# A change to a kernel

A Trainium2 kernel in Tile for eight cores. Each change is traced through the code before it is run; then its result is given, and at the end why.

## The inputs

From the reference program:

~~~python
kernel_name = 'mk_adj_resnorm_d4_adj_r2_f84c0d'
~~~

The reference program's inputs, by name, type and shape, before any split over the cores:

~~~text
x: bfloat16 [4096, 128]
adj: bfloat16 [4096, 4096]
L0_gnn_w_global: bfloat16 [1]
L0_gnn_w_local: bfloat16 [4096]
L0_gnn_W_agg: bfloat16 [128, 128]
L1_gnn_H_v: bfloat16 [128, 1]
L2_gnn_W1: bfloat16 [128, 16]
L2_gnn_W2: bfloat16 [16, 128, 128]
L2_gnn_b: bfloat16 [16, 128]
L3_gnn_W: bfloat16 [128, 128]
L3_gnn_b: bfloat16 [128]
~~~

## The kernel

This version passes the check below.

~~~python
import concourse.bass as bass
from concourse import mybir
from concourse.masks import make_identity
AF = mybir.ActivationFunctionType
OP = mybir.AluOpType
AX = mybir.AxisListType
ET = mybir.EngineType
BF = mybir.dt.bfloat16
F32 = mybir.dt.float32
I32 = mybir.dt.int32
EPS = 1e-5
RING = ("core_a", "core_b", "hbm")
SUM_LO, SUM_HI = 0.007, 8000.0
POOL_MUL = ((0, 2, 4), (6, 7))
SPLIT_Z = (0, 1, 2, 3, 4)
GATHER = "R p q f -> S p R q f"
def input_shard_spec():
    return {"adj": (RING, None), "L0_gnn_w_local": (RING,)}
def kernel(tc, ins, outs):
    nc = tc.nc
    pid = nc.sync.partition_id()
    with tc.sbuf_pool(name="const", bufs=1) as cp, tc.sbuf_pool(name="work", bufs=1) as wk, \
            tc.psum_pool(name="psum", bufs=1) as pp:
        with tc.manual_schedule():
            body(tc, nc, pid, ins, outs, cp, wk, pp)
def body(tc, nc, pid, ins, outs, cp, wk, pp):
    x, adj, out = ins["x"], ins["adj"], outs[0]
    act, dve, pool, pe, sp = nc.scalar, nc.vector, nc.gpsimd, nc.tensor, nc.sync
    A = cp.tile([128, 8, 4, 512], BF, name="A")
    AT = cp.tile([128, 32, 512], BF, name="AT")
    MK = cp.tile([128, 2, 32, 256], BF, name="MK")
    ZE = cp.tile([128, 2, 32, 256], BF, name="ZE")
    xs = cp.tile([128, 16, 2, 128], BF, name="xs")
    xo = cp.tile([128, 4, 128], BF, name="xo")
    sc_all = cp.tile([128, 2, 8, 2], F32, name="sc_all")
    x1_all = cp.tile([128, 2, 8, 2, 129], BF, name="x1_all")
    z_all = cp.tile([128, 2, 8, 2, 129], BF, name="z_all")
    def as_rows(t):
        return t[:].rearrange("p h r q f -> p (h r q f)")[:, 0:4096].rearrange(
            "p (h r q f) -> p h r q f", h=2, r=8, q=2)
    x3_all, o_all = as_rows(x1_all), as_rows(z_all)
    scf32 = ZE[:, 1].rearrange("p t i -> p (t i)").bitcast(F32)
    base = scf32[:, 2048:2560].rearrange("p (b f) -> p b f", b=4)
    sB = scf32[:, 2560:3072]
    wagg = cp.tile([128, 128], BF, name="wagg")
    w1 = cp.tile([128, 16], BF, name="w1")
    w2 = cp.tile([128, 16, 128], BF, name="w2")
    b2 = cp.tile([16, 128], BF, name="b2")
    w3 = cp.tile([128, 128], BF, name="w3")
    hb = cp.tile([128, 128], BF, name="hb")
    b3 = cp.tile([128, 128], BF, name="b3")
    wl = cp.tile([128, 4], BF, name="wl")
    wg = cp.tile([128, 1], BF, name="wg")
    def bank(i, shape, dt, name):
        return pp.tile(shape, dt, name=name, tag=f"b{i}")
    def blocks(h):
        return (2 * h, 2 * h + 1)
    def cols(h):
        return slice(256 * h, 256 * h + 256)
    xr = x.rearrange("(u p q) f -> p u q f", u=16, q=2)
    ar = adj.rearrange("(h p q) j -> p h q j", h=2, q=2)
    def load_a(r):
        for h in range(2):
            eng = act if h and r == 0 else sp
            eng.dma_start(out=A[:, r, 2 * h:2 * h + 2], in_=ar[:, h, :, 512 * r:512 * r + 512])
    def load_x(u0, u1):
        sp.dma_start(out=xs[:, u0:u1], in_=xr[:, u0:u1])
    load_a(0)
    act.preload_act_table_set("natural_log_exp_and_others")
    load_a(1)
    load_x(0, 4)
    load_a(2)
    load_x(4, 8)
    load_a(3)
    load_x(8, 12)
    sp.dma_start(out=wl[:].rearrange("p (h q) -> p h q", h=2),
                 in_=ins["L0_gnn_w_local"].rearrange("(h p q) -> p h q", h=2, q=2))
    sp.dma_start(out=wg[:], in_=ins["L0_gnn_w_global"][:].partition_broadcast(128))
    load_a(4)
    load_a(5)
    load_x(12, 16)
    load_a(6)
    load_a(7)
    sp.dma_start(out=xo[:].rearrange("p (h q) f -> p h q f", h=2),
                 in_=x[bass.ds(pid * 512, 512), :].rearrange("(h p q) f -> p h q f", h=2, q=2))
    sp.dma_start(out=wagg[:], in_=ins["L0_gnn_W_agg"][:, :])
    sp.dma_start(out=hb[:], in_=ins["L1_gnn_H_v"][:, :].rearrange("f o -> (o f)").partition_broadcast(128))
    sp.dma_start(out=w3[:], in_=ins["L3_gnn_W"][:, :])
    sp.dma_start(out=w1[:], in_=ins["L2_gnn_W1"][:, :])
    sp.dma_start(out=b2[:], in_=ins["L2_gnn_b"][:, :])
    sp.dma_start(out=b3[:], in_=ins["L3_gnn_b"][:].partition_broadcast(128))
    sp.dma_start(out=w2[:], in_=ins["L2_gnn_W2"].rearrange("k c f -> c k f"))
    idb = cp.tile([128, 128], BF, name="idb")
    idf = cp.tile([128, 128], F32, name="idf")
    ones = cp.tile([128, 128], F32, name="ones")
    ones_b = cp.tile([128, 1], BF, name="ones_b")
    epst = cp.tile([128, 1], F32, name="epst")
    x1b = wk.tile([128, 4, 129], BF, name="x1b")
    zb = wk.tile([128, 4, 129], BF, name="zb")
    dve.memset(ZE[:, 0, 0:2], 0.0)
    dve.memset(ones[:], 1.0)
    dve.memset(epst[:], EPS)
    make_identity(nc, idb[:])
    make_identity(nc, idf[:])
    pool.memset(ones_b[:], 1.0)
    pool.memset(x1b[:, :, 128:129], 1.0)
    pool.memset(zb[:, :, 128:129], 1.0)
    def keep_clock(n, i, src, w=128):
        warm = bank(i, [128, 512], F32, "warm")
        for k in range(n * 512 // w):
            c = slice(w * k % 512, w * k % 512 + w)
            pe.matmul(warm[:, c], lhsT=src[:, 0:128], rhs=src[:, c], start=True, stop=True, skip_group_check=True)
    keep_clock(7, 1, ZE[:, 0, 0:2, :].rearrange("p t i -> p (t i)"))
    with tc.collective(replica_groups=[list(range(8))], sems=11,
                       shared_outs=[sc_all[:], x1_all[:], z_all[:]]) as cc:
        sems = iter(cc.sems)
        def send(dst, src, pat=GATHER):
            sem = next(sems)
            inc = cc.remote_dma_broadcast_einops(dst, src, remote_sem=sem, repeat=pat)
            return lambda: cc.wait_inc(sem, inc, acquire=[dst])
        def ln_stats(y, bs, name):
            n = len(bs)
            st = wk.tile([128, n, 6], F32, name=name + "st")
            mv = wk.tile([128, n, 2], F32, name=name + "mv")
            rs = wk.tile([128, n], F32, name=name + "rs")
            nm = wk.tile([128, n], F32, name=name + "nm")
            for i, b in enumerate(bs):
                dve.bn_stats(st[:, i], y[:, b])
            for i in range(n):
                dve.bn_aggr(mv[:, i], st[:, i])
            return mv, rs, nm
        def ln_rstd(mv, rs):
            act.activation(rs[:], mv[:, :, 1], AF.Ln, bias=epst[:, 0:1])
            act.activation(rs[:], rs[:], AF.Exp, scale=-0.5)
        def ln_shift(mv, rs, nm):
            dve.scalar_tensor_tensor(nm[:], mv[:, :, 0], -1.0, rs[:], OP.mult, OP.mult)
        def ln_apply(dst, y, bs, rs, nm, engines):
            for i, b in enumerate(bs):
                e = engines[i]
                if e == "a":
                    act.activation(dst(b), y[:, b], AF.Identity, scale=rs[:, i:i + 1], bias=nm[:, i:i + 1])
                else:
                    eng = dve if e == "v" else pool
                    eng.tensor_scalar(dst(b), y[:, b], rs[:, i:i + 1], nm[:, i:i + 1], OP.mult, OP.add)
        sg = wk.tile([128, 5], F32, name="sg")
        s = wk.tile([128, 4], F32, name="s")
        s2 = wk.tile([128, 4], F32, name="s2")
        hc = wk.tile([128, 128], F32, name="hc")
        hm = wk.tile([128, 1], F32, name="hm")
        gb = wk.tile([128, 512], BF, name="gb")
        w3T = wk.tile([128, 128], BF, name="w3T")
        y = wk.tile([128, 4, 128], F32, name="y")
        g_ps = [bank(i, [128, 256], F32, f"g{i}") for i in (0, 3)]
        def slots(u):
            t = 16 * (u % 2) + 2 * (u // 2)
            return slice(t, t + 2)
        def transposes(u):
            p = bank(4 + u % 4, [128, 2, 4, 128], BF, "tp")
            for b in range(4):
                for q in range(2):
                    pe.transpose(p[:, q, b, :], A[:, u // 2, b, 256 * (u % 2) + q:256 * (u % 2) + 256:2], idb[:])
            dst = AT[:, slots(u)].rearrange("p k (b i) -> p k b i", b=4)
            if u in (1, 4, 7, 10, 13, 15):
                dve.tensor_copy(dst, p[:])
            else:
                act.copy(dst, p[:])
        def layer0(u, h):
            for q in range(2):
                pe.matmul(g_ps[h][:], lhsT=xs[:, u, q, :], rhs=AT[:, slots(u)][:, q, cols(h)],
                          start=(u == 0 and q == 0), stop=(u == 15 and q == 1))
        def mask(u, eng=dve, halves=(0, 1)):
            grp = slots(u).start // 4
            for h in halves:
                mk, at = MK[:, h, slots(u)], AT[:, slots(u), cols(h)]
                if grp in POOL_MUL[h]:
                    if eng is dve:
                        eng.tensor_scalar(mk, at, 0.0, None, OP.not_equal)
                    else:
                        eng.tensor_scalar(mk, at, 0.0, 0.0, OP.is_equal, OP.is_equal)
                else:
                    eng.tensor_scalar(mk, at, 0.0, -1.0, OP.is_equal, OP.mult)
        for u in range(16):
            if u == 15:
                mask(13)
            transposes(u)
            if u >= 2:
                layer0(u - 2, 0)
                layer0(u - 2, 1)
            if 2 <= u <= 14:
                mask(u - 2)
            if u == 9:
                dve.tensor_scalar(sg[:, 0:4], wl[:], -1.0, 87.0, OP.mult, OP.min)
                dve.tensor_scalar(sg[:, 4:5], wg[:], -1.0, 87.0, OP.mult, OP.min)
            if u == 10:
                act.activation(sg[:], sg[:], AF.Exp)
            if u == 11:
                dve.tensor_scalar(sg[:], sg[:], 1.0, None, OP.add)
                dve.reciprocal(sg[:], sg[:])
                dve.tensor_scalar(s[:], sg[:, 0:4], sg[:, 4:5], None, OP.mult)
                dve.tensor_scalar(s2[:], s[:], -1.0, 2.0, OP.mult, OP.add)
            if u == 13:
                ps = bank(1, [128, 512], F32, "ps")
                for b in range(4):
                    pe.transpose(ps[:, 128 * b:128 * b + 128], s[:, b:b + 1].to_broadcast([128, 128]), idf[:])
            if u == 14:
                act.copy(sB, ps[:])
        for b in range(4):
            pool.tensor_scalar(base[:, b], xo[:, b], s2[:, b:b + 1], 0.0, OP.mult, OP.add)
        for h in range(2):
            layer0(14, h)
            layer0(15, h)
        mask(14, pool, (0,))
        mask(15, pool, (0,))
        x1f = wk.tile([128, 4, 128], F32, name="x1f")
        sco = wk.tile([128, 4], F32, name="sco")
        junk = wk.tile([128, 4, 128], BF, name="junk")
        sraw = wk.tile([128, 4], F32, name="sraw")
        pa = [bank(1 + h, [128, 2, 128], F32, f"pa{h}") for h in range(2)]
        scf = sc_all[:].rearrange("p h r q -> p (h r q)")
        def gate(h):
            dve.tensor_tensor(gb[:, cols(h)], g_ps[h][:], sB[:, cols(h)], OP.mult)
            for q in range(2):
                b = 2 * h + q
                pe.matmul(pa[h][:, q], lhsT=gb[:, b * 128:(b + 1) * 128], rhs=wagg[:],
                          start=(q == 0), stop=True, skip_group_check=True)
        def stats0(h):
            dve.scalar_tensor_tensor(y[:, 2 * h:2 * h + 2], pa[h][:], 0.0, base[:, 2 * h:2 * h + 2], OP.max, OP.add)
            return ln_stats(y, blocks(h), f"l0{h}")
        def scores(h, rs):
            for b in blocks(h):
                dve.tensor_tensor_reduce(junk[:, b], y[:, b], hc[:], 1.0, 0.0, OP.mult, OP.add, sraw[:, b:b + 1])
            dve.tensor_tensor(sco[:, 2 * h:2 * h + 2], sraw[:, 2 * h:2 * h + 2], rs[:], OP.mult)
            return send(sc_all[:, h], sco[:, 2 * h:2 * h + 2], "R p q -> S p R q")
        def rows1(h, mv, rs, nm, engines):
            ln_shift(mv, rs, nm)
            ln_apply(lambda b: x1b[:, b, 0:128], y, blocks(h), rs, nm, engines)
            return send(x1_all[:, h], x1b[:, 2 * h:2 * h + 2])
        def logits(h, g):
            for t in range(4 * g, 4 * g + 4):
                at = AT[:, t].rearrange("p (h i) -> p h i", h=2)
                if g in SPLIT_Z:
                    dve.tensor_scalar(ZE[:, h, t], at[:, h], scf[:, t:t + 1], 60.0, OP.mult, OP.min)
                elif h == 0:
                    dve.tensor_scalar(ZE[:, :, t], at, scf[:, t:t + 1], 60.0, OP.mult, OP.min)
        def exps(h, g):
            ze = ZE[:, h, 4 * g:4 * g + 4]
            act.activation(ze, ze, AF.Exp)
        def mul_mask(h, g):
            ze = ZE[:, h, 4 * g:4 * g + 4]
            pool.tensor_tensor(ze, ze, MK[:, h, 4 * g:4 * g + 4], OP.mult)
        gate(0)
        gate(1)
        dve.tensor_reduce(hm[:], hb[:], AX.X, OP.add)
        dve.tensor_scalar(hm[:], hm[:], 1.0 / 128, None, OP.mult)
        dve.tensor_scalar(hc[:], hb[:], hm[:, 0:1], None, OP.subtract)
        tw = bank(5, [128, 128], BF, "tw")
        pe.transpose(tw[:], w3[:], idb[:])
        act.copy(w3T[:], tw[:])
        keep_clock(12, 4, AT[:, 0, :])
        keep_clock(7, 4, AT[:, 0, :], 64)
        l0 = ln0 = stats0(0)
        ln_rstd(*ln0[:2])
        w_sc = [scores(0, ln0[1])]
        w_x1 = [rows1(0, *ln0, "va")]
        mask(14, pool, (1,))
        w_sc[0]()
        l1 = ln1 = stats0(1)
        ln_rstd(*ln1[:2])
        for g in range(2):
            logits(0, g)
            exps(0, g)
        w_sc.append(scores(1, ln1[1]))
        w_x1.append(rows1(1, *ln1, "vp"))
        w_x1[0]()
        w_sc[1]()
        w_x1[1]()
        x2b = wk.tile([128, 4, 128], BF, name="x2b")
        x2f = wk.tile([128, 4, 128], F32, name="x2f")
        x3b = wk.tile([128, 4, 128], BF, name="x3b")
        x3f = x1f
        ob = wk.tile([128, 4, 128], BF, name="ob")
        y2 = wk.tile([128, 4, 128], F32, name="y2")
        y3 = y4 = y2
        rec = wk.tile([128, 4], F32, name="rec")
        nT = wk.tile([16, 512], BF, name="nT")
        x2T = wk.tile([128, 512], BF, name="x2T")
        yb = wk.tile([128, 512], BF, name="yb")
        base3 = wk.tile([128, 4, 128], F32, name="base3")
        rsum = wk.tile([128, 4], F32, name="rsum")
        okq = wk.tile([128, 2, 2], BF, name="okq")
        oki = wk.tile([1, 1], I32, name="oki")
        u_sb = wk.tile([128, 4, 4, 256], BF, name="u_sb")
        node = wk.tile([128, 2, 16], BF, name="node")
        nbs = wk.tile([128, 4, 256], BF, name="nbs")
        x1v = x1_all[:].rearrange("p h r q f -> p (h r q) f")
        zv = z_all[:].rearrange("p h r q f -> p (h r q) f")
        x3v = x3_all.rearrange("p h r q f -> p (h r q) f")
        num = [bank(h, [128, 2, 256], F32, f"num{h}") for h in range(2)]
        started = set()
        def attend(src, h, gs, stop=False):
            for g in gs:
                for t in range(4 * g, 4 * g + 4):
                    for q in range(2):
                        pe.matmul(num[h][:, q, 0:129], lhsT=src[:, h, t, 128 * q:128 * q + 128], rhs=x1v[:, t, :],
                                  start=(h not in started), stop=(stop and g == gs[-1] and t % 4 == 3), skip_group_check=True)
                        started.add(h)
        def row_sums(h):
            rc, sm = rec[:, 2 * h:2 * h + 2], num[h][:, :, 128]
            dve.tensor_scalar(rc, sm, 1e-30, None, OP.max)
            dve.tensor_scalar(okq[:, h], sm, SUM_LO, None, OP.is_ge)
            dve.reciprocal(rc, rc)
            dve.scalar_tensor_tensor(okq[:, h], sm, SUM_HI, okq[:, h], OP.is_le, OP.mult)
        def count_ok(h):
            for q in range(2):
                pe.matmul(ck[:], lhsT=ones_b[:], rhs=okq[:, h, q:q + 1],
                          start=(h == 0 and q == 0), stop=(h == 1 and q == 1), skip_group_check=True)
        def residual1(h):
            for q in range(2):
                b = 2 * h + q
                dve.scalar_tensor_tensor(y2[:, b], num[h][:, q, 0:128], rec[:, b:b + 1], x1f[:, b], OP.mult, OP.add)
        def x2_t(h):
            tp = bank(3, [128, 256], BF, "tp2")
            for q in range(2):
                pe.transpose(tp[:, q * 128:(q + 1) * 128], x2b[:, 2 * h + q], idb[:])
            dve.tensor_copy(x2T[:, cols(h)], tp[:])
        def nodes(h):
            nd = bank(3, [128, 2, 16], F32, "nd")
            for q in range(2):
                c = 256 * h + 128 * q
                pe.matmul(nd[:, q], lhsT=x2T[:, c:c + 128], rhs=w1[:], start=(q == 0), stop=True, skip_group_check=True)
            dve.tensor_copy(node[:], nd[:])
        spreads = {}
        def spread(h, g):
            nb = spreads[h, g] = bank(4 + (g if h else g % 3), [128, 4, 256], BF, "nb")
            for i in range(4):
                for q in range(2):
                    pe.transpose(nb[:, i, q * 128:(q + 1) * 128],
                                 node[:, q, 4 * g + i:4 * g + i + 1].to_broadcast([128, 128]), idb[:])
        def scale_x(h, g):
            dve.tensor_tensor(u_sb[:, g], spreads[h, g][:], x2T[:, cols(h)].unsqueeze(1).to_broadcast([128, 4, 256]), OP.mult)
        def contract(h, g, zp):
            for i in range(4):
                for q in range(2):
                    split = isinstance(zp, list)
                    pe.matmul(zp[q][:] if split else zp[:, q], lhsT=u_sb[:, g, i, q * 128:(q + 1) * 128],
                              rhs=w2[:, 4 * g + i], start=(g == 0 and i == 0 and (split or q == 0)), stop=(i == 3), skip_group_check=True)
        def node_n(h):
            np_ = bank(h, [16, 256], F32, "np")
            pe.matmul(np_[:], lhsT=w1[:], rhs=x2T[:, cols(h)], start=True, stop=True)
            act.copy(nT[:, cols(h)], np_[:])
        for g in range(2, 8):
            logits(0, g)
            exps(0, g)
            if g == 6:
                mask(15, dve, (1,))
        for g in POOL_MUL[0]:
            mul_mask(0, g)
        attend(MK, 0, [1, 3])
        attend(ZE, 0, [1])
        attend(MK, 1, [0, 1, 2])
        attend(MK, 0, [5])
        attend(ZE, 0, [0, 3])
        attend(MK, 0, [6])
        attend(ZE, 0, [2])
        attend(MK, 0, [7])
        attend(ZE, 0, [5, 6, 4, 7], stop=True)
        for g in (5, 6, 7):
            exps(1, g)
        logits(1, 0)
        ln_apply(lambda b: x1f[:, b], y, blocks(0), l0[1], l0[2], "vv")
        logits(1, 1)
        ck = bank(2, [1, 1], F32, "ck")
        row_sums(0)
        residual1(0)
        ln0 = ln_stats(y2, blocks(0), "l10")
        attend(MK, 1, [3, 4, 5])
        count_ok(0)
        logits(1, 2)
        ln_rstd(*ln0[:2])
        ln_shift(*ln0)
        ln_apply(lambda b: x2b[:, b], y2, blocks(0), *ln0[1:], "vv")
        exps(1, 0)
        exps(1, 1)
        mul_mask(1, 6)
        mul_mask(1, 7)
        ln_apply(lambda b: x2f[:, b], y2, blocks(0), *ln0[1:], "pp")
        exps(1, 2)
        attend(ZE, 1, [5])
        x2_t(0)
        attend(ZE, 1, [0])
        logits(1, 3)
        exps(1, 3)
        nodes(0)
        logits(1, 4)
        exps(1, 4)
        attend(ZE, 1, [6, 1, 7])
        spread(0, 0)
        scale_x(0, 0)
        attend(ZE, 1, [2])
        spread(0, 1)
        ln_apply(lambda b: x1f[:, b], y, blocks(1), l1[1], l1[2], "aa")
        attend(ZE, 1, [3])
        scale_x(0, 1)
        attend(ZE, 1, [4], stop=True)
        spread(0, 2)
        act.copy(nbs[:], spreads[0, 2][:])
        pool.tensor_tensor(u_sb[:, 2], nbs[:], x2T[:, cols(0)].unsqueeze(1).to_broadcast([128, 4, 256]), OP.mult)
        row_sums(1)
        spread(0, 3)
        count_ok(1)
        residual1(1)
        zp0 = bank(7, [128, 2, 128], F32, "zp0")
        contract(0, 0, zp0)
        contract(0, 1, zp0)
        ln1 = ln_stats(y2, blocks(1), "l11")
        dve.tensor_scalar(oki[:], ck[:], 511.5, None, OP.is_ge)
        scale_x(0, 3)
        contract(0, 3, zp0)
        ln_rstd(*ln1[:2])
        ln_shift(*ln1)
        ln_apply(lambda b: x2b[:, b], y2, blocks(1), *ln1[1:], "va")
        ln_apply(lambda b: x2f[:, b], y2, blocks(1), *ln1[1:], "pp")
        ok = nc.values_load(oki[0:1, 0:1], engines=[ET.PE, ET.Activation, ET.DVE, ET.Pool, ET.SP], min_val=0, max_val=1)
        with tc.If(ok < 1):
            with tc.sbuf_pool(name="fb", bufs=1) as fb:
                mrow = fb.tile([128, 4], F32, name="mrow")
                dgt = fb.tile([128, 128], F32, name="dgt")
                rm = fb.tile([128, 4], F32, name="rm")
                ef = fb.tile([128, 4, 128], BF, name="ef")
                eT = fb.tile([128, 4, 128], BF, name="eT")
                xs32 = xs[:].rearrange("p u q f -> p (u q f)").bitcast(F32)
                acc = xs32[:, 0:516].rearrange("p (b f) -> p b f", b=4)
                zf = xs32[:, 516:1028].rearrange("p (b f) -> p b f", b=4)
                pen = xs32[:, 1028:1540].rearrange("p (b f) -> p b f", b=4)
                sP = bank(4, [128, 128], F32, "sP")
                tP = bank(5, [128, 4, 128], BF, "tP")
                oP = [bank(h, [128, 2, 256], F32, f"oP{h}") for h in range(2)]
                A6 = A[:].rearrange("p r b (h c q) -> p r b h c q", h=2, q=2)
                def true_logits(r, b):
                    dve.tensor_scalar(dgt[:], idf[:], sc_all[:, b // 2, bass.ds(r, 1), b % 2], None, OP.mult)
                    pe.matmul(sP[:], lhsT=ones[:], rhs=dgt[:], start=True, stop=True)
                    a = A6[:, bass.ds(r, 1), :, b // 2, :, b % 2].rearrange("p r b c -> p (r b) c")
                    dve.tensor_scalar(pen, a, 0.0, -3e38, OP.is_equal, OP.mult)
                    for i in range(4):
                        dve.tensor_tensor(zf[:, i], a[:, i], sP[:], OP.mult)
                    dve.tensor_tensor(zf, zf, pen, OP.add)
                dve.memset(mrow[:], -1e38)
                dve.memset(acc, 0.0)
                with tc.For_i(0, 8, 1) as r:
                    for b in range(4):
                        true_logits(r, b)
                        dve.tensor_reduce(rm[:], zf, AX.X, OP.max)
                        dve.tensor_tensor(mrow[:], mrow[:], rm[:], OP.max)
                dve.tensor_scalar(mrow[:], mrow[:], -1.0, None, OP.mult)
                with tc.For_i(0, 8, 1) as r:
                    for b in range(4):
                        true_logits(r, b)
                        for i in range(4):
                            act.activation(ef[:, i], zf[:, i], AF.Exp, bias=mrow[:, i:i + 1])
                            pe.transpose(tP[:, i], ef[:, i], idb[:])
                        dve.tensor_copy(eT[:], tP[:])
                        xv = x1_all[:, b // 2, bass.ds(r, 1), b % 2, :].rearrange("p r f -> p (r f)")
                        for i in range(4):
                            pe.matmul(oP[i // 2][:, i % 2, 0:129], lhsT=eT[:, i], rhs=xv,
                                      start=(i % 2 == 0), stop=True, skip_group_check=True)
                        for h in range(2):
                            dve.tensor_tensor(acc[:, 2 * h:2 * h + 2], acc[:, 2 * h:2 * h + 2], oP[h][:, :, 0:129], OP.add)
                dve.tensor_scalar(mrow[:], acc[:, :, 128], 1e-30, None, OP.max)
                dve.reciprocal(mrow[:], mrow[:])
                for i in range(4):
                    dve.scalar_tensor_tensor(y2[:, i], acc[:, i, 0:128], mrow[:, i:i + 1], x1f[:, i], OP.mult, OP.add)
                lnf = ln_stats(y2, (0, 1, 2, 3), "fb")
                ln_rstd(*lnf[:2])
                ln_shift(*lnf)
                ln_apply(lambda b: x2b[:, b], y2, (0, 1, 2, 3), *lnf[1:], "vvvv")
                ln_apply(lambda b: x2f[:, b], y2, (0, 1, 2, 3), *lnf[1:], "vvvv")
                x2_t(0)
                nodes(0)
                with tc.For_i(0, 4, 1) as g:
                    nb = bank(4, [128, 4, 256], BF, "nb")
                    for i in range(4):
                        for q in range(2):
                            nk = node[:, q, bass.ds(4 * g + i, 1)].to_broadcast([128, 128])
                            pe.transpose(nb[:, i, q * 128:(q + 1) * 128], nk, idb[:])
                    ug = u_sb[:, bass.ds(g, 1)].rearrange("p o k i -> p (o k) i")
                    dve.tensor_tensor(ug, nb[:], x2T[:, cols(0)].unsqueeze(1).to_broadcast([128, 4, 256]), OP.mult)
                for g in (0, 1, 3):
                    contract(0, g, zp0)
        x2_t(1)
        contract(0, 2, zp0)
        act.copy(zb[:, 0:2, 0:128], zp0[:])
        w_z = [send(z_all[:, 0], zb[:, 0:2])]
        nodes(1)
        node_n(0)
        node_n(1)
        zp1 = [bank(i, [128, 128], F32, f"zp1{i}") for i in (2, 3)]
        acc2 = [bank(h, [128, 2, 256], F32, f"acc{h}") for h in range(2)]
        def node_bias(h):
            for q in range(2):
                b = 2 * h + q
                pe.matmul(acc2[h][:, q, 0:128], lhsT=nT[:, b * 128:(b + 1) * 128], rhs=b2[:],
                          start=(q == 0), stop=False, skip_group_check=True)
        def spmm2(ih, ts):
            for t in ts:
                for q in range(2):
                    b = 2 * ih + q
                    pe.matmul(acc2[ih][:, q, 0:129], lhsT=AT[:, t, b * 128:(b + 1) * 128], rhs=zv[:, t, :],
                              start=False, stop=(t == 31), skip_group_check=True)
        for g in range(4):
            spread(1, g)
            scale_x(1, g)
        for g in range(4):
            contract(1, g, zp1)
        act.copy(zb[:, 2, 0:128], zp1[0][:])
        dve.tensor_copy(zb[:, 3, 0:128], zp1[1][:])
        w_z.append(send(z_all[:, 1], zb[:, 2:4]))
        w_z[0]()
        w_z[1]()
        node_bias(0)
        node_bias(1)
        spmm2(0, range(16))
        spmm2(1, range(6))
        spmm2(0, range(16, 32))
        spmm2(1, range(6, 32))
        w_x3 = []
        for h in range(2):
            dve.scalar_tensor_tensor(y3[:, 2 * h:2 * h + 2], acc2[h][:, :, 0:128], 0.0,
                                     x2f[:, 2 * h:2 * h + 2], OP.max, OP.add)
            ln = ln_stats(y3, blocks(h), f"l2{h}")
            ln_rstd(*ln[:2])
            ln_shift(*ln)
            ln_apply(lambda b: x3b[:, b], y3, blocks(h), *ln[1:], "va")
            w_x3.append(send(x3_all[:, h], x3b[:, 2 * h:2 * h + 2]))
            act.copy(rsum[:, 2 * h:2 * h + 2], acc2[h][:, :, 128])
            ln_apply(lambda b: x3f[:, b], y3, blocks(h), *ln[1:], "pp")
        for w in w_x3:
            w()
        for b in range(4):
            dve.scalar_tensor_tensor(base3[:, b], b3[:], rsum[:, b:b + 1], x3f[:, b], OP.mult, OP.add)
        outr = out.rearrange("(r h p q) f -> h p r q f", r=8, h=2, q=2)
        parts = ((0, 1), (2,), (3,))
        g3 = [bank(4 + i, [128, 128 * len(bs)], F32, f"g3{i}") for i, bs in enumerate(parts)]
        p4 = [bank((7, 0, 1)[i], [128, len(bs), 128], F32, f"p4{i}") for i, bs in enumerate(parts)]
        w_o = []
        def span(i):
            return slice(128 * parts[i][0], 128 * parts[i][-1] + 128)
        def spmm3(i, ts):
            for t in ts:
                pe.matmul(g3[i][:], lhsT=x3v[:, t, :], rhs=AT[:, t, span(i)], start=(t == 0), stop=(t == 31))
        def times_w(i):
            for q, b in enumerate(parts[i]):
                pe.matmul(p4[i][:, q], lhsT=yb[:, b * 128:(b + 1) * 128], rhs=w3T[:],
                          start=(q == 0), stop=True, skip_group_check=True)
        def last_stats(i):
            bs = parts[i]
            b0, b1 = bs[0], bs[-1] + 1
            dve.tensor_tensor(y4[:, b0:b1], p4[i][:], base3[:, b0:b1], OP.add)
            return ln_stats(y4, bs, f"l3{i}")
        def last_apply(i, ln, engines):
            bs = parts[i]
            b0, b1 = bs[0], bs[-1] + 1
            ln_shift(*ln)
            ln_apply(lambda b: ob[:, b], y4, bs, *ln[1:], engines)
            if i == 0:
                w_o.append(send(o_all[:, 0], ob[:, b0:b1]))
            else:
                w_o.append(send(o_all[:, 1, :, i - 1], ob[:, b0], "R p f -> S p R f"))
        spmm3(0, range(16))
        spmm3(1, range(16))
        spmm3(2, range(2))
        spmm3(0, range(16, 32))
        dve.tensor_copy(yb[:, span(0)], g3[0][:])
        spmm3(1, range(16, 25))
        times_w(0)
        spmm3(1, range(25, 32))
        act.copy(yb[:, span(1)], g3[1][:])
        ln = last_stats(0)
        ln_rstd(*ln[:2])
        spmm3(2, range(2, 8))
        times_w(1)
        spmm3(2, range(8, 32))
        last_apply(0, ln, "vv")
        act.copy(yb[:, span(2)], g3[2][:])
        times_w(2)
        ln = last_stats(1)
        ln_rstd(*ln[:2])
        ln2 = last_stats(2)
        last_apply(1, ln, "v")
        ln_rstd(*ln2[:2])
        last_apply(2, ln2, "v")
        w_o[0]()
        sp.dma_start(out=outr[0], in_=o_all[:, 0])
        w_o[1]()
        w_o[2]()
        sp.dma_start(out=outr[1], in_=o_all[:, 1])
~~~

## The check

Each version is built for the chip and then run in the instruction-level simulator with its race detector on. The run must end, and the outputs must be finite and agree with the reference within bounds. A version can fail by a data race, a semaphore race, a deadlock, NaN or inf, wrong values, a read of memory that it has not written, or a refusal by the build. The simulator fills memory that was never written with NaN and refuses most reads of bytes that still belong to an earlier tile. Tile gives a tile its slot at its first write; tiles of one tag take their slots in the order in which the code first writes them, while other ready work may be reordered; a deadlock over slots is found when the kernel is built.

## Change 1, to the kernel above

~~~diff
--- before.py
+++ after.py
@@ -123,25 +123,25 @@
             st = wk.tile([128, n, 6], F32, name=name + "st")
             mv = wk.tile([128, n, 2], F32, name=name + "mv")
             rs = wk.tile([128, n], F32, name=name + "rs")
-            nm = wk.tile([128, n], F32, name=name + "nm")
             for i, b in enumerate(bs):
                 dve.bn_stats(st[:, i], y[:, b])
             for i in range(n):
                 dve.bn_aggr(mv[:, i], st[:, i])
-            return mv, rs, nm
+            return mv, rs
         def ln_rstd(mv, rs):
             act.activation(rs[:], mv[:, :, 1], AF.Ln, bias=epst[:, 0:1])
             act.activation(rs[:], rs[:], AF.Exp, scale=-0.5)
-        def ln_shift(mv, rs, nm):
-            dve.scalar_tensor_tensor(nm[:], mv[:, :, 0], -1.0, rs[:], OP.mult, OP.mult)
-        def ln_apply(dst, y, bs, rs, nm, engines):
-            for i, b in enumerate(bs):
-                e = engines[i]
+        def ln_apply(dst, y, bs, mv, rs, engines):
+            nm = None
+            for i, (b, e) in enumerate(zip(bs, engines)):
                 if e == "a":
+                    if nm is None:
+                        nm = wk.tile([128, len(bs)], F32, name=f"nm{nc.next_id()}")
+                        dve.scalar_tensor_tensor(nm[:], mv[:, :, 0], -1.0, rs[:], OP.mult, OP.mult)
                     act.activation(dst(b), y[:, b], AF.Identity, scale=rs[:, i:i + 1], bias=nm[:, i:i + 1])
                 else:
                     eng = dve if e == "v" else pool
-                    eng.tensor_scalar(dst(b), y[:, b], rs[:, i:i + 1], nm[:, i:i + 1], OP.mult, OP.add)
+                    eng.tensor_scalar(dst(b), y[:, b], mv[:, i, 0:1], rs[:, i:i + 1], OP.subtract, OP.mult)
         sg = wk.tile([128, 5], F32, name="sg")
         s = wk.tile([128, 4], F32, name="s")
         s2 = wk.tile([128, 4], F32, name="s2")
@@ -206,6 +206,9 @@
                 act.copy(sB, ps[:])
         for b in range(4):
             pool.tensor_scalar(base[:, b], xo[:, b], s2[:, b:b + 1], 0.0, OP.mult, OP.add)
+        dve.tensor_reduce(hm[:], hb[:], AX.X, OP.add)
+        dve.tensor_scalar(hm[:], hm[:], 1.0 / 128, None, OP.mult)
+        dve.tensor_scalar(hc[:], hb[:], hm[:, 0:1], None, OP.subtract)
         for h in range(2):
             layer0(14, h)
             layer0(15, h)
@@ -229,11 +232,12 @@
         def scores(h, rs):
             for b in blocks(h):
                 dve.tensor_tensor_reduce(junk[:, b], y[:, b], hc[:], 1.0, 0.0, OP.mult, OP.add, sraw[:, b:b + 1])
+            if h:
+                logits(0, 2)
             dve.tensor_tensor(sco[:, 2 * h:2 * h + 2], sraw[:, 2 * h:2 * h + 2], rs[:], OP.mult)
             return send(sc_all[:, h], sco[:, 2 * h:2 * h + 2], "R p q -> S p R q")
-        def rows1(h, mv, rs, nm, engines):
-            ln_shift(mv, rs, nm)
-            ln_apply(lambda b: x1b[:, b, 0:128], y, blocks(h), rs, nm, engines)
+        def rows1(h, mv, rs, engines):
+            ln_apply(lambda b: x1b[:, b, 0:128], y, blocks(h), mv, rs, engines)
             return send(x1_all[:, h], x1b[:, 2 * h:2 * h + 2])
         def logits(h, g):
             for t in range(4 * g, 4 * g + 4):
@@ -250,27 +254,24 @@
             pool.tensor_tensor(ze, ze, MK[:, h, 4 * g:4 * g + 4], OP.mult)
         gate(0)
         gate(1)
-        dve.tensor_reduce(hm[:], hb[:], AX.X, OP.add)
-        dve.tensor_scalar(hm[:], hm[:], 1.0 / 128, None, OP.mult)
-        dve.tensor_scalar(hc[:], hb[:], hm[:, 0:1], None, OP.subtract)
         tw = bank(5, [128, 128], BF, "tw")
         pe.transpose(tw[:], w3[:], idb[:])
         act.copy(w3T[:], tw[:])
-        keep_clock(12, 4, AT[:, 0, :])
-        keep_clock(7, 4, AT[:, 0, :], 64)
+        keep_clock(12, 4, AT[:, 0, :], 64)
+        keep_clock(3, 4, AT[:, 0, :], 32)
         l0 = ln0 = stats0(0)
-        ln_rstd(*ln0[:2])
+        ln_rstd(*ln0)
         w_sc = [scores(0, ln0[1])]
-        w_x1 = [rows1(0, *ln0, "va")]
+        w_x1 = [rows1(0, *ln0, "ap")]
         mask(14, pool, (1,))
         w_sc[0]()
         l1 = ln1 = stats0(1)
-        ln_rstd(*ln1[:2])
+        ln_rstd(*ln1)
         for g in range(2):
             logits(0, g)
             exps(0, g)
         w_sc.append(scores(1, ln1[1]))
-        w_x1.append(rows1(1, *ln1, "vp"))
+        w_x1.append(rows1(1, *ln1, "pp"))
         w_x1[0]()
         w_sc[1]()
         w_x1[1]()
@@ -291,7 +292,6 @@
         oki = wk.tile([1, 1], I32, name="oki")
         u_sb = wk.tile([128, 4, 4, 256], BF, name="u_sb")
         node = wk.tile([128, 2, 16], BF, name="node")
-        nbs = wk.tile([128, 4, 256], BF, name="nbs")
         x1v = x1_all[:].rearrange("p h r q f -> p (h r q) f")
         zv = z_all[:].rearrange("p h r q f -> p (h r q) f")
         x3v = x3_all.rearrange("p h r q f -> p (h r q) f")
@@ -330,11 +330,13 @@
                 pe.matmul(nd[:, q], lhsT=x2T[:, c:c + 128], rhs=w1[:], start=(q == 0), stop=True, skip_group_check=True)
             dve.tensor_copy(node[:], nd[:])
         spreads = {}
-        def spread(h, g):
-            nb = spreads[h, g] = bank(4 + (g if h else g % 3), [128, 4, 256], BF, "nb")
+        def spread(h, g, b=None):
+            spreads[h, g] = bank(b or (4, 5, 6, 4, 5, 6, 4, 5)[4 * h + g], [128, 4, 256], BF, "nb")
+            fill_spread(h, g)
+        def fill_spread(h, g):
             for i in range(4):
                 for q in range(2):
-                    pe.transpose(nb[:, i, q * 128:(q + 1) * 128],
+                    pe.transpose(spreads[h, g][:, i, q * 128:(q + 1) * 128],
                                  node[:, q, 4 * g + i:4 * g + i + 1].to_broadcast([128, 128]), idb[:])
         def scale_x(h, g):
             dve.tensor_tensor(u_sb[:, g], spreads[h, g][:], x2T[:, cols(h)].unsqueeze(1).to_broadcast([128, 4, 256]), OP.mult)
@@ -349,7 +351,8 @@
             pe.matmul(np_[:], lhsT=w1[:], rhs=x2T[:, cols(h)], start=True, stop=True)
             act.copy(nT[:, cols(h)], np_[:])
         for g in range(2, 8):
-            logits(0, g)
+            if g > 2:
+                logits(0, g)
             exps(0, g)
             if g == 6:
                 mask(15, dve, (1,))
@@ -367,7 +370,7 @@
         for g in (5, 6, 7):
             exps(1, g)
         logits(1, 0)
-        ln_apply(lambda b: x1f[:, b], y, blocks(0), l0[1], l0[2], "vv")
+        ln_apply(lambda b: x1f[:, b], y, blocks(0), *l0, "vv")
         logits(1, 1)
         ck = bank(2, [1, 1], F32, "ck")
         row_sums(0)
@@ -376,14 +379,13 @@
         attend(MK, 1, [3, 4, 5])
         count_ok(0)
         logits(1, 2)
-        ln_rstd(*ln0[:2])
-        ln_shift(*ln0)
-        ln_apply(lambda b: x2b[:, b], y2, blocks(0), *ln0[1:], "vv")
+        ln_rstd(*ln0)
+        ln_apply(lambda b: x2b[:, b], y2, blocks(0), *ln0, "vv")
         exps(1, 0)
         exps(1, 1)
         mul_mask(1, 6)
         mul_mask(1, 7)
-        ln_apply(lambda b: x2f[:, b], y2, blocks(0), *ln0[1:], "pp")
+        ln_apply(lambda b: x2f[:, b], y2, blocks(0), *ln0, "pp")
         exps(1, 2)
         attend(ZE, 1, [5])
         x2_t(0)
@@ -393,33 +395,26 @@
         nodes(0)
         logits(1, 4)
         exps(1, 4)
-        attend(ZE, 1, [6, 1, 7])
+        attend(ZE, 1, [6, 1])
         spread(0, 0)
+        ln_apply(lambda b: x1f[:, b], y, blocks(1), *l1, "vv")
         scale_x(0, 0)
-        attend(ZE, 1, [2])
+        attend(ZE, 1, [7, 2, 3, 4], stop=True)
         spread(0, 1)
-        ln_apply(lambda b: x1f[:, b], y, blocks(1), l1[1], l1[2], "aa")
-        attend(ZE, 1, [3])
-        scale_x(0, 1)
-        attend(ZE, 1, [4], stop=True)
-        spread(0, 2)
-        act.copy(nbs[:], spreads[0, 2][:])
-        pool.tensor_tensor(u_sb[:, 2], nbs[:], x2T[:, cols(0)].unsqueeze(1).to_broadcast([128, 4, 256]), OP.mult)
         row_sums(1)
-        spread(0, 3)
         count_ok(1)
         residual1(1)
+        spread(0, 2)
+        spread(0, 3)
+        ln1 = ln_stats(y2, blocks(1), "l11")
+        dve.tensor_scalar(oki[:], ck[:], 511.5, None, OP.is_ge)
         zp0 = bank(7, [128, 2, 128], F32, "zp0")
         contract(0, 0, zp0)
+        scale_x(0, 1)
         contract(0, 1, zp0)
-        ln1 = ln_stats(y2, blocks(1), "l11")
-        dve.tensor_scalar(oki[:], ck[:], 511.5, None, OP.is_ge)
-        scale_x(0, 3)
-        contract(0, 3, zp0)
-        ln_rstd(*ln1[:2])
-        ln_shift(*ln1)
-        ln_apply(lambda b: x2b[:, b], y2, blocks(1), *ln1[1:], "va")
-        ln_apply(lambda b: x2f[:, b], y2, blocks(1), *ln1[1:], "pp")
+        ln_rstd(*ln1)
+        ln_apply(lambda b: x2b[:, b], y2, blocks(1), *ln1, "vv")
+        ln_apply(lambda b: x2f[:, b], y2, blocks(1), *ln1, "pp")
         ok = nc.values_load(oki[0:1, 0:1], engines=[ET.PE, ET.Activation, ET.DVE, ET.Pool, ET.SP], min_val=0, max_val=1)
         with tc.If(ok < 1):
             with tc.sbuf_pool(name="fb", bufs=1) as fb:
@@ -432,7 +427,7 @@
                 acc = xs32[:, 0:516].rearrange("p (b f) -> p b f", b=4)
                 zf = xs32[:, 516:1028].rearrange("p (b f) -> p b f", b=4)
                 pen = xs32[:, 1028:1540].rearrange("p (b f) -> p b f", b=4)
-                sP = bank(4, [128, 128], F32, "sP")
+                sP = bank(2, [128, 128], F32, "sP")
                 tP = bank(5, [128, 4, 128], BF, "tP")
                 oP = [bank(h, [128, 2, 256], F32, f"oP{h}") for h in range(2)]
                 A6 = A[:].rearrange("p r b (h c q) -> p r b h c q", h=2, q=2)
@@ -470,29 +465,24 @@
                 for i in range(4):
                     dve.scalar_tensor_tensor(y2[:, i], acc[:, i, 0:128], mrow[:, i:i + 1], x1f[:, i], OP.mult, OP.add)
                 lnf = ln_stats(y2, (0, 1, 2, 3), "fb")
-                ln_rstd(*lnf[:2])
-                ln_shift(*lnf)
-                ln_apply(lambda b: x2b[:, b], y2, (0, 1, 2, 3), *lnf[1:], "vvvv")
-                ln_apply(lambda b: x2f[:, b], y2, (0, 1, 2, 3), *lnf[1:], "vvvv")
+                ln_rstd(*lnf)
+                ln_apply(lambda b: x2b[:, b], y2, (0, 1, 2, 3), *lnf, "vvvv")
+                ln_apply(lambda b: x2f[:, b], y2, (0, 1, 2, 3), *lnf, "vvvv")
                 x2_t(0)
                 nodes(0)
-                with tc.For_i(0, 4, 1) as g:
-                    nb = bank(4, [128, 4, 256], BF, "nb")
-                    for i in range(4):
-                        for q in range(2):
-                            nk = node[:, q, bass.ds(4 * g + i, 1)].to_broadcast([128, 128])
-                            pe.transpose(nb[:, i, q * 128:(q + 1) * 128], nk, idb[:])
-                    ug = u_sb[:, bass.ds(g, 1)].rearrange("p o k i -> p (o k) i")
-                    dve.tensor_tensor(ug, nb[:], x2T[:, cols(0)].unsqueeze(1).to_broadcast([128, 4, 256]), OP.mult)
-                for g in (0, 1, 3):
+                for g in range(2):
+                    spread(0, g, 5)
+                    scale_x(0, g)
                     contract(0, g, zp0)
+                for g in (2, 3):
+                    fill_spread(0, g)
         x2_t(1)
-        contract(0, 2, zp0)
-        act.copy(zb[:, 0:2, 0:128], zp0[:])
-        w_z = [send(z_all[:, 0], zb[:, 0:2])]
+        scale_x(0, 2)
         nodes(1)
+        scale_x(0, 3)
         node_n(0)
         node_n(1)
+        contract(0, 2, zp0)
         zp1 = [bank(i, [128, 128], F32, f"zp1{i}") for i in (2, 3)]
         acc2 = [bank(h, [128, 2, 256], F32, f"acc{h}") for h in range(2)]
         def node_bias(h):
@@ -509,6 +499,10 @@
         for g in range(4):
             spread(1, g)
             scale_x(1, g)
+            if g == 0:
+                contract(0, 3, zp0)
+                act.copy(zb[:, 0:2, 0:128], zp0[:])
+                w_z = [send(z_all[:, 0], zb[:, 0:2])]
         for g in range(4):
             contract(1, g, zp1)
         act.copy(zb[:, 2, 0:128], zp1[0][:])
@@ -519,20 +513,18 @@
         node_bias(0)
         node_bias(1)
         spmm2(0, range(16))
-        spmm2(1, range(6))
         spmm2(0, range(16, 32))
-        spmm2(1, range(6, 32))
+        spmm2(1, range(32))
         w_x3 = []
         for h in range(2):
             dve.scalar_tensor_tensor(y3[:, 2 * h:2 * h + 2], acc2[h][:, :, 0:128], 0.0,
                                      x2f[:, 2 * h:2 * h + 2], OP.max, OP.add)
             ln = ln_stats(y3, blocks(h), f"l2{h}")
-            ln_rstd(*ln[:2])
-            ln_shift(*ln)
-            ln_apply(lambda b: x3b[:, b], y3, blocks(h), *ln[1:], "va")
+            ln_rstd(*ln)
+            ln_apply(lambda b: x3b[:, b], y3, blocks(h), *ln, "va")
             w_x3.append(send(x3_all[:, h], x3b[:, 2 * h:2 * h + 2]))
             act.copy(rsum[:, 2 * h:2 * h + 2], acc2[h][:, :, 128])
-            ln_apply(lambda b: x3f[:, b], y3, blocks(h), *ln[1:], "pp")
+            ln_apply(lambda b: x3f[:, b], y3, blocks(h), *ln, "pp")
         for w in w_x3:
             w()
         for b in range(4):
@@ -559,8 +551,7 @@
         def last_apply(i, ln, engines):
             bs = parts[i]
             b0, b1 = bs[0], bs[-1] + 1
-            ln_shift(*ln)
-            ln_apply(lambda b: ob[:, b], y4, bs, *ln[1:], engines)
+            ln_apply(lambda b: ob[:, b], y4, bs, *ln, engines)
             if i == 0:
                 w_o.append(send(o_all[:, 0], ob[:, b0:b1]))
             else:
@@ -575,7 +566,7 @@
         spmm3(1, range(25, 32))
         act.copy(yb[:, span(1)], g3[1][:])
         ln = last_stats(0)
-        ln_rstd(*ln[:2])
+        ln_rstd(*ln)
         spmm3(2, range(2, 8))
         times_w(1)
         spmm3(2, range(8, 32))
@@ -583,10 +574,10 @@
         act.copy(yb[:, span(2)], g3[2][:])
         times_w(2)
         ln = last_stats(1)
-        ln_rstd(*ln[:2])
+        ln_rstd(*ln)
         ln2 = last_stats(2)
         last_apply(1, ln, "v")
-        ln_rstd(*ln2[:2])
+        ln_rstd(*ln2)
         last_apply(2, ln2, "v")
         w_o[0]()
         sp.dma_start(out=outr[0], in_=o_all[:, 0])
~~~

### Trace

1. The hunks, in order.
- `ln_stats` returns `(mv, rs)`. `ln_shift` is gone, and `ln_apply` makes `nm` only for an "a" block. DVE and Pool blocks now use `mv[:, i, 0:1]` and `rs` with subtract, mult.
- `hm`/`hc` move ahead of the last `layer0` calls.
- `scores(1)` calls `logits(0, 2)`. `rows1` becomes "ap" and "pp".
- `keep_clock` widths become 64 and 32, on bank 4.
- `nbs` and the Pool multiply go. `spread` takes a bank from `(4,5,6,4,5,6,4,5)`, and `fill_spread` is new.
- The g==2 logits are skipped in the loop. The `x1f` half 1 apply moves and becomes "vv". The order of spread, scale and contract changes.
- In the `If`, `sP` goes to bank 2, groups 0 and 1 are unrolled on bank 5, and groups 2 and 3 are refilled.
- After the `If`: `scale_x(0,2)`, `scale_x(0,3)`, a later `contract(0,2)`, and `contract(0,3)` plus the first z send inside the spread(1) loop.
- `spmm2(1)` becomes one run of 32.

2. Does every caller match the new signature? `ln_rstd(*ln0)` receives mv, rs. `ln_apply(dst, y, bs, *ln, engines)` receives mv, rs, engines. `rows1(0, *ln0, "ap")` binds h, mv, rs, engines. `l0` and `l1` hold the tuples from before `ln0` and `ln1` are rebound. `last_apply` and the "vvvv" calls have as many letters as blocks, so `zip` drops none. Every call agrees.

3. Is the arithmetic equal? Old: y·rs + (−mean·rs). New: (y − mean)·rs. `mv[:, i, 0:1]` is the mean that `nm` used, and index i is local to `bs` in both. The two pointer scalars are both F32, so they have the same dtype, which the Trainium skill's VectorE page requires of two in one instruction. Pool forms read only SBUF (`y`, `y2`, `y3`), never PSUM.

4. Is `nm` written before ACT reads it? For "ap", i=0 makes `nm` on DVE over all of `mv[:, :, 0]`, then ACT reads `nm[:, 0:1]`. For "va" in x3b, i=1 makes it and reads `nm[:, 1:2]`; the write covers both columns. Each is a fresh tile named by `nc.next_id()`. That method's definition is not in the printed lines. Each `nm` is 8 bytes per partition, while `nbs` gave up 2048, so space shrinks.

5. Does `logits(0, 2)` read scores that have arrived? It reads `scf[:, 8..11]`. `sc_all` is (h r q), so columns 0 to 15 are half 0, and `w_sc[0]()` stands before `scores(1, ...)`. It writes `ZE[:, 0, 8..11]`, g=2 being in `SPLIT_Z`. The aliases `base` and `sB` lie in `ZE[:, 1]`, F32 2048 to 3071, which is bf16 4096 to 6143, slots 16 to 23 of the other half. No clash. `exps(0, 2)` comes in the later loop, where `if g > 2` stops a second write. `logits` is defined after `scores` but before the first call.

6. Does moving `hc` stall anything in a circle? DVE waits there for the `hb` DMA, which sits on the SP queue behind loads that wait on no compute. `hc` still precedes `scores(0)`.

7. Bank walk for b4. `warm` ends with `keep_clock`; spread(0,0) writes b4; `scale_x(0,0)` reads it; spread(0,3) writes b4 afterwards in the code. Its last reader is `scale_x(0,3)`, after the `If`. spread(1,2) takes b4 after that, then g3[0]. Would `sP` on b4 have met the live spread(0,3)? It would, but it is now on bank 2.

8. b5. `tw` is read by `act.copy(w3T...)`. spread(0,1) is read by `scale_x(0,1)`, before the `If`. In the `If`, `tP` has its last read in the second loop, then spread(0,0,5), scale, spread(0,1,5), scale. After it: spread(1,0), `scale_x(1,0)`, spread(1,3) (index 7, bank 5), scale, then g3[1]. Each old tile's last reader precedes the next first write.

9. b6: spread(0,2) is read by `scale_x(0,2)` after the `If`; spread(1,1) follows. b2: `pa1`, then `ck`, whose last reader is the `oki` compare before the `If`; then `sP` in the `If`, then `zp1[0]`. b3: `nd` of `nodes(1)` is copied out before `contract(1, 0, zp1)`. b0 and b1: `num` is last read in `residual1`, then `np`, then `acc2`. b7: `zp0` lives from `contract(0,0)` to `act.copy(zb...)`, and p4[0] comes far later. No slot waits on a later instruction.

10. Does `zp0` accumulate right? Not taken: groups 0, 1 before, then 2, 3 after; only g=0, i=0, q=0 has start. The Trainium skill's PSUM page says that this clears bits over the bank, so q=1's first write overwrites and all later ones add. Taken: `contract(0, 0, zp0)` in the `If` starts again, discarding the old groups 0 and 1; `contract(0,1)` adds; 2 and 3 come after. Both paths sum four groups once.

11. Does the fallback refresh groups 2 and 3? `x2_t(0)`, `nodes(0)` renew x2T and `node`, then `fill_spread(0, 2)` and `(0, 3)` transpose the new `node` into the same tiles, because only keys (0,0) and (0,1) were rebound. Transposes overwrite. `scale_x(0,2)`, `scale_x(0,3)` then read the new x2T half 0; `x2_t(1)` writes only `cols(1)`. `nodes(1)` overwrites `node` after both fills.

12. Is `u_sb` overwritten early? `scale_x(1,0)` writes slot 0 after `contract(0,0)`; slot 3 is read by `contract(0,3)` at g==0, and `scale_x(1,3)` comes at g==3. Slots 1 and 2 were contracted before the loop. `scale_x(1,2)` follows `contract(0,2)`. Clean.

13. Engine cycle: PE does spread(0,0), attend, spread(0,1), `count_ok(1)` which waits for DVE `row_sums(1)`; DVE's earlier waits are spread(0,0) and the finished attend, both earlier on PE. spread(0,3) waits for `scale_x(0,0)`, already ahead on DVE. `contract(0,1)` waits for `scale_x(0,1)`, whose DVE predecessors need `ck`, complete by then. No circle.

14. `x1f` half 1 is now written by DVE ahead of `residual1(1)`, from `y`, which `y2` does not alias.

15. Collective order: sends stay sc0, x1 0, sc1, x1 1, z0, z1, x3 0, x3 1, and three o, eleven for `sems=11`. Can a peer's x3 land in `x1_all` while this core still reads x1? A peer sends x3 only after `w_z[0]` and `w_z[1]`, and both sends here follow the attends and the `If`. o lands in `z_all` only after both x3 waits; x3 half 1 needs `acc2[1]`, the end of `spmm2(1)`. The new `spmm2` order keeps start and stop: `node_bias` starts, t==31 stops.

16. `keep_clock(3, 4, ..., 32)` runs 48 matmuls with columns 0 to 511 in steps of 32; all in bounds and unread.

17. Weighing: no fault was found. The riskiest access is `scale_x(0, 2)` and `scale_x(0, 3)` reading tiles kept alive across the `If`; it is closed by `fill_spread(0, g)` on the taken path and by `sP` leaving bank 4. The remaining doubt is the unseen `nc.next_id` and how the builder treats tiles refilled inside an `If`. The forecast is a pass.

Verdict before the run: it passes the check (chance of passing: 84 in 100).

### Result

The version passed the check.

## Why change 1 passed

A near version deadlocked:

~~~text
concourse.bass_interp.DeadlockException: Deadlock detected!
Tile nb_1335 (needed by I-1336, InstMatmult from kernel.py::339) is waiting for a slot of tag 'b4' of pool 'psum' (bufs=1); all of that tag's slots are held by nb_1073.
If the tiles on a line above must be live at the same time, raise bufs= for their tag or give some of them another tag.
Core 0, ins I-1337, InstMatmult from kernel.py::339 deadlocked waiting for instruction I-1336, InstMatmult from kernel.py::339 to start in instruction I-1337
Core 0, ins I-1338, InstMatmult from kernel.py::339 deadlocked waiting for instruction I-1336, InstMatmult from kernel.py::339 to start in instruction I-1338
[cut]
~~~

From that version to this one:

~~~diff
--- before.py
+++ after.py
@@ -331,6 +331,6 @@
             dve.tensor_copy(node[:], nd[:])
         spreads = {}
-        def spread(h, g):
-            spreads[h, g] = bank((4, 5, 6, 4, 5, 6, 4, 5)[4 * h + g], [128, 4, 256], BF, "nb")
+        def spread(h, g, b=None):
+            spreads[h, g] = bank(b or (4, 5, 6, 4, 5, 6, 4, 5)[4 * h + g], [128, 4, 256], BF, "nb")
             fill_spread(h, g)
         def fill_spread(h, g):
@@ -472,5 +472,5 @@
                 nodes(0)
                 for g in range(2):
-                    spread(0, g)
+                    spread(0, g, 5)
                     scale_x(0, g)
                     contract(0, g, zp0)
~~~

The riskiest spot is bank 4 across the `If`. Outside it, `spread(0, 3)` takes b4 from `(4, 5, 6, 4, 5, 6, 4, 5)`. The last reader of that tile, `scale_x(0, 3)`, stands after the `If`, so the b4 slot stays held throughout the arm, with one slot per tag.

The near version's arm ran `spread(0, g)`, and g=0 picks bank 4. The message says that nb_1335, needed by I-1336, waits for tag 'b4', held by nb_1073, which is likely the tile of `spread(0, 3)`. That tile could be freed only by a reader placed after the arm, so the wait closes on itself.

Here `spread(0, g, 5)` with `bank(b or ...)` puts groups 0 and 1 on b5. `tP` has been read for the last time there, and each `scale_x(0, g)` frees the slot for the next. `fill_spread(0, g)` rewrites groups 2 and 3 in the tiles they already hold and asks for no slot. `sP` on bank 2 takes the slot that `ck` gave up, so it stays off b4 as well.

The rule comes from the message: tiles live at the same time cannot share a tag with `bufs=1`.

On a chip. No chip run of this version is shown, and a pass in the simulator leaves that open.

The trace in hindsight. The forecast was right. Steps 7 and 8 decided it: step 7 put the last reader of `spread(0,3)` after the `If`, and step 8 placed `spread(0,0,5)` on b5 behind `tP`.

Step 9 is false in "`num` is last read in `residual1`, then `np`": `oP` takes b0 and b1 between them, and its last reader, the `acc` addition, comes before `np`.

Step 17 credits `fill_spread(0, g)` and "`sP` leaving bank 4" and leaves out the argument 5 of `spread(0, g, 5)`; the near version's message shows that it was needed as well.

The doubts over `nc.next_id` and over tiles refilled inside an `If` rested on unseen code; the build settles both. Whether the fallback arm's values are right is not shown by the printed result.

To carry over. When a PSUM tile's last reader moves past a conditional, list every tile first written inside the arm and check that none takes the same single-slot tag.
